# A change to a kernel

A Trainium2 kernel in raw Bass. Each change is traced through the code before it is run; then its result is given, and at the end why.

## The reference

~~~python
import numpy as np
import jax
import jax.numpy as jnp
def _softmax(x, axis=-1):
    return jax.nn.softmax(x, axis=axis)
def _gelu(x):
    return jax.nn.gelu(x, approximate=True)
def _silu(x):
    return jax.nn.silu(x)
def _sigmoid(x):
    return jax.nn.sigmoid(x)
def _layernorm(x, axis=-1, eps=1e-05):
    m = jnp.mean(x, axis=axis, keepdims=True)
    v = jnp.var(x, axis=axis, keepdims=True)
    return (x - m) / jnp.sqrt(v + eps)
def _scatter_add(tgt, idx, src, axis=0):
    return tgt.at[idx].add(src)
def _segment_sum(src, seg, n):
    return jax.ops.segment_sum(src, seg, n)
kernel_name = 'mk_adaln_d1_jaxref_r8_cde214'
def setup_inputs(seed: int=0):
    np.random.seed(seed)
    _w = jnp.asarray
    def _L0_attn_setup():
        import math
        import jax, jax.numpy as jnp
        import numpy as np
        N_HEADS = 16
        D_EMBED = 128
        key = jax.random.key(seed)
        ks = jax.random.split(key, 5)
        b, l, d = (2, 256, D_EMBED)
        return {'x': jax.random.normal(ks[0], (b, l, d), dtype=jnp.float32), 'w_in': jax.random.normal(ks[1], (3 * d, d), dtype=jnp.float32) * 0.02, 'b_in': jax.random.normal(ks[2], (3 * d,), dtype=jnp.float32) * 0.02, 'w_out': jax.random.normal(ks[3], (d, d), dtype=jnp.float32) * 0.02, 'b_out': jax.random.normal(ks[4], (d,), dtype=jnp.float32) * 0.02}
    _L0_attn_in = _L0_attn_setup()
    def _L0_ffn_setup():
        import jax, jax.numpy as jnp
        import numpy as np
        B, S, D, E, F = (2, 256, 128, 14, 256)
        key = jax.random.key(seed)
        k = jax.random.split(key, 4)
        h = jax.random.normal(k[0], (B, S, D), dtype=jnp.float32)
        router_w = jax.random.normal(k[1], (D, E), dtype=jnp.float32) * 0.02
        w1 = jax.random.uniform(k[2], (E, D, F), dtype=jnp.float32, minval=-1.0, maxval=1.0) * float(np.sqrt(6.0 / D))
        w2 = jax.random.uniform(k[3], (E, F, D), dtype=jnp.float32, minval=-1.0, maxval=1.0) * float(np.sqrt(6.0 / F))
        b1 = jnp.zeros((E, F), dtype=jnp.float32)
        b2 = jnp.zeros((E, D), dtype=jnp.float32)
        return {'h': h, 'router_w': router_w, 'w1': w1, 'b1': b1, 'w2': w2, 'b2': b2}
    _L0_ffn_in = _L0_ffn_setup()
    _L0_c = _w((lambda *s: np.random.randn(*s).astype(np.float32) * 0.05)(32, 128))
    _L0_wmod = _w((lambda *s: np.random.randn(*s).astype(np.float32) * 0.05)(128, 6 * 128) * 128 ** (-0.5))
    _d = {'L0_attn_x': _L0_attn_in['x'], 'L0_attn_w_in': _L0_attn_in['w_in'], 'L0_attn_b_in': _L0_attn_in['b_in'], 'L0_attn_w_out': _L0_attn_in['w_out'], 'L0_attn_b_out': _L0_attn_in['b_out'], 'L0_ffn_router_w': _L0_ffn_in['router_w'], 'L0_ffn_w1': _L0_ffn_in['w1'], 'L0_ffn_b1': _L0_ffn_in['b1'], 'L0_ffn_w2': _L0_ffn_in['w2'], 'L0_ffn_b2': _L0_ffn_in['b2'], 'L0_c': _L0_c, 'L0_wmod': _L0_wmod}
    _x0 = _d['L0_attn_x']
    _d['L0_attn_x'] = jax.random.normal(jax.random.fold_in(jax.random.key(seed), 1), (32, 256, 128), dtype=_x0.dtype)
    del _x0
    return _d
def reference(L0_attn_x, L0_attn_w_in, L0_attn_b_in, L0_attn_w_out, L0_attn_b_out, L0_ffn_router_w, L0_ffn_w1, L0_ffn_b1, L0_ffn_w2, L0_ffn_b2, L0_c, L0_wmod):
    def _L0_attn_ref(x, w_in, b_in, w_out, b_out):
        import math
        import jax, jax.numpy as jnp
        import numpy as np
        N_HEADS = 16
        D_EMBED = 128
        b, l, d = x.shape
        h = N_HEADS
        scale = 1.0 / math.sqrt(d // h)
        x_proj = (x @ w_in.T + b_in).reshape(b, l, h, -1)
        q, k, v = jnp.split(x_proj, 3, axis=-1)
        att = jnp.einsum('blhd,bmhd->blmh', q, k) * scale
        att = jax.nn.softmax(att, axis=2)
        opt = jnp.einsum('blmh,blhd->blhd', att, v).reshape(b, l, d)
        return opt @ w_out.T + b_out
    def _L0_ffn_ref(h, router_w, w1, b1, w2, b2):
        import jax, jax.numpy as jnp
        import numpy as np
        B, S, D, E, F = (2, 256, 128, 14, 256)
        Bb, Ss, Dd = h.shape
        x = h.reshape(-1, Dd)
        logits = x @ router_w
        assignments = jnp.argmax(logits, axis=-1)
        probs = jax.nn.softmax(logits, axis=-1)
        weights = jnp.take_along_axis(probs, assignments[:, None], axis=1)[:, 0]
        hid = jnp.einsum('nd,edf->nef', x, w1) + b1
        hid = jax.nn.gelu(hid, approximate=False)
        all_out = jnp.einsum('nef,efd->ned', hid, w2) + b2
        sel = jnp.take_along_axis(all_out, assignments[:, None, None], axis=1)[:, 0, :]
        moe_out = (sel * weights[:, None]).reshape(Bb, Ss, Dd)
        return moe_out
    x = L0_attn_x
    mod = (_silu(L0_c) @ L0_wmod).reshape(L0_c.shape[0], 6, 1, -1)
    sa, ca, ga, sb, cb, gb = (mod[:, 0], mod[:, 1], mod[:, 2], mod[:, 3], mod[:, 4], mod[:, 5])
    ga = (2 * (ga >= 0) - 1) * jnp.maximum(jnp.abs(ga), 0.25)
    gb = (2 * (gb >= 0) - 1) * jnp.maximum(jnp.abs(gb), 0.25)
    h = _layernorm(x, axis=-1) * (1 + ca) + sa
    x = x + ga * _L0_attn_ref(h, L0_attn_w_in, L0_attn_b_in, L0_attn_w_out, L0_attn_b_out)
    h = _layernorm(x, axis=-1) * (1 + cb) + sb
    x = x + gb * _L0_ffn_ref(h, L0_ffn_router_w, L0_ffn_w1, L0_ffn_b1, L0_ffn_w2, L0_ffn_b2)
    return x
_drawn_inputs = setup_inputs
def setup_inputs(seed=0):
    import zlib
    import numpy as np
    out = dict(_drawn_inputs(seed))
    spreads = {'L0_ffn_b1': (0.0, 2.0), 'L0_ffn_b2': (0.0, 2.0)}
    factors = {'L0_attn_w_in': 4.175, 'L0_attn_b_in': 8.0, 'L0_attn_w_out': 4.152, 'L0_attn_b_out': 8.0}
    for name, (base, spread) in spreads.items():
        noise = np.random.default_rng([zlib.crc32(name.encode()), seed]).standard_normal(out[name].shape)
        drawn = base * np.exp(spread * noise) if base else spread * noise
        out[name] = jnp.asarray(drawn.astype(out[name].dtype))
    for name, factor in factors.items():
        out[name] = (out[name] * factor).astype(out[name].dtype)
    return out
~~~

## The kernel

This version passes the check below. Parts that the changes do not touch are left out, as marked.

~~~python
from contextlib import ExitStack
import concourse.bass as bass
from concourse import mybir
from concourse.alu_op_type import AluOpType as ALU
F32 = mybir.dt.float32
BF16 = mybir.dt.bfloat16
I32 = mybir.dt.int32
ACT = mybir.ActivationFunctionType
AX_X = mybir.AxisListType.X
ds = bass.ds
P = 128
D = 128
B = 32
L = 256
LT = L // P
T = B * LT
NTOK = B * L
H = 16
DH = D // H
E = 14
F = 256
FH = F // P
SCALE = float(DH) ** -0.5
# ... lines 24 to 27 left out
assert PAIRS * 4 == LT * H
Q_PART = [0, 1, 2, 0, 1, 0]
K_PART = [0, 0, 0, 1, 1, 2]
COMBOS = len(Q_PART)
# ... lines 32 to 38 stand in the diff
NT = T + E - 1
TURNS = NT // SLOTS
AT_W1, AT_W2, AT_OUT = 2, 4, 5
BUFS = 4
W1X = F + FH
X_CHUNKS = [(0, 1), (1, 2), (2, 4), (4, 8), (8, B)]
MODROWS = 5
MOD_GA, MOD_BIAS, MOD_SCALE, MOD_SHIFT, MOD_GB = range(MODROWS)
def need(eng, sem, value):
    if isinstance(value, int) and value <= 0:
        return
    eng.wait_ge(sem, value)
class Steps:
    def __init__(self, eng, sem, held):
        self.eng, self.sem, self.held, self.base, self.n = eng, sem, held, 0, 0
    def then(self, ins):
        self.after(self.did(ins))
# ... lines 56 to 59 left out
    def after(self, n, plain=False):
# ... lines 61 to 71 left out
class Batch:
    def __init__(self, i, k):
        self.i, self.k = i, k
        self.n = k if isinstance(i, int) and i == 0 else TURN * i + k
    def there(self):
        return not isinstance(self.n, int) or 0 <= self.n < B
    def ago(self, j):
        return Batch(self.i, self.k - j)
    def slot(self, ring):
        return self.k % ring
    def earlier(self, ring):
        assert TURN % ring == 0
        if isinstance(self.i, int) and self.i == 0:
            return self.k // ring
        return (TURN // ring) * self.i + self.k // ring
    def done(self, ahead=0):
        if isinstance(self.n, int):
            return min(self.n + 1 + ahead, B)
# ... lines 90 to 95 stand in the diff
    for k in range(PEELED):
        iteration(Batch(0, k))
    turns = (B - PEELED - 4) // TURN
    assert PEELED + 4 + TURN * turns == B
    if before_loop:
        before_loop()
    with eng.Fori(0, turns) as i:
        if steps:
            steps.enter(i, per_turn)
        for n in range(TURN):
            iteration(Batch(i, PEELED + n))
    if steps:
        steps.leave(turns)
    for k in range(PEELED + TURN * turns, B):
        iteration(Batch(0, k))
    drain()
def in_range(j):
    return not isinstance(j, int) or 0 <= j < NT
def over_tiles(eng, step, lag):
# ... lines 115 to 119 left out
    for j in range(TURNS * SLOTS, NT + lag):
        step(j, j % SLOTS, j // SLOTS)
def build_adaln_attention_moe(nc, x, w_qkv, b_qk, b_v, w_out, b_out, router_w, w1x, w2, b2, c_t, wmod,
                              ident, before, expert_row, first_row, tile_numbers, token_numbers, out):
    with ExitStack() as ctx:
        def sb(name, shape, dt=F32):
            return ctx.enter_context(nc.sbuf_tensor(name, shape, dt))
        def ps(name, shape, dt=F32):
            return ctx.enter_context(nc.psum_tensor(name, shape, dt))
        def sem(name):
            return ctx.enter_context(nc.semaphore(name))
        def dram(name, shape, dt=F32):
            return nc.dram_tensor(name, shape, dt, kind="Internal").ap()
        mod_rows = dram("mod_rows", (B, MODROWS * D))
        parts_dram = dram("parts_dram", (2, 2, 3, P, L), BF16)
        table = dram("table", (PAD_AT + P, ROW))
# ... lines 136 to 147 left out
        b_out_s = sb("b_out_s", [B, D])
# ... lines 149 to 152 left out
        expert_s = sb("expert_s", [P, 3, E])
        c_s = sb("c_s", [P, B])
        silu_s = sb("silu_s", [P, 3, B])
        wmod_s = sb("wmod_s", [P, 6 * D])
        mod_s = sb("mod_s", [B, 6 * D])
        rows_out = sb("rows_out", [B, MODROWS, D])
        mod_tmp = sb("mod_tmp", [B, 3, 2 * D])
        shift_a = sb("shift_a", [P, B])
# ... lines 161 to 169 stand in the diff
        k_stack = [sb(f"k_stack{p}", [P, HALF, L], BF16) for p in range(2)]
        bn1 = sb("bn1", [P, LT, 6])
        bn2 = sb("bn2", [P, LT, 6])
        mv = sb("mv", [P, 2, LT, 2])
# ... lines 174 to 177 left out
        h_t = [sb(f"h_t{r}", [P, L]) for r in range(TURN)]
# ... lines 179 to 186 left out
        mod_b = [sb(f"mod_b{r}", [P, MODROWS, D]) for r in range(TURN)]
# ... lines 188 to 191 left out
        rows = [sb(f"rows{r}", [P, LT, ROW]) for r in range(3)]
        top = sb("top", [P, LT])
        below = sb("below", [P, LT, E])
        exp_l = sb("exp_l", [P, LT, E])
# ... lines 196 to 200 left out
        place_i = [sb(f"place_i{r}", [P, LT], I32) for r in range(3)]
        next_row = sb("next_row", [P, E])
        token_id = sb("token_id", [P, LT], I32)
        count_f = sb("count_f", [P, 8, E])
        count_i = sb("count_i", [P, 2, E], I32)
# ... lines 206 to 218 stand in the diff
        hid = sb("hid", [P, BUFS, FH, P])
        y_biased_s = sb("y_biased_s", [P, 2, D])
        y_gated_s = sb("y_gated_s", [P, 2, D])
        out_s = [out_room[:, s, :] for s in range(SLOTS)]
# ... lines 223 to 235 left out
        map_out = [side_a[0:1, n * NT:n * NT + NT] for n in range(2)]
# ... lines 237 to 244 left out
        x_loaded = [sem(f"x_loaded{n}") for n in range(len(X_CHUNKS))]
# ... lines 246 to 253 left out
        mod_b_loaded = [sem(f"mod_b_loaded{r}") for r in range(TURN)]
        pad_set = sem("pad_set")
        pad_stored = sem("pad_stored")
# ... lines 257 to 292 left out
        expl_ready = sem("expl_ready")
        hot_ready = sem("hot_ready")
        ranked = sem("ranked")
        counted = sem("counted")
        placed = sem("placed")
# ... lines 298 to 308 stand in the diff
        w1_ready = sem("w1_ready")
        hid_done = sem("hid_done")
        hid_ready = sem("hid_ready")
        y_done = sem("y_done")
# ... lines 313 to 321 left out
        def load_many(eng, row, at, n, low, high):
            return nc.values_load_multi_w_load_instructions(
                row[0:1, ds(at, n)], (eng.engine,), min_val=low, max_val=high,
                skip_runtime_bounds_check_because="counts and experts are bounded by the shapes")[1]
        def split_by(eng, steps, b):
            eng.wait_ge(qk_ready, b.done())
# ... lines 328 to 330 left out
            steps.then(eng.tensor_copy(parts[:, p, :, 0, :], qk[:, :, :]))
            steps.then(eng.tensor_tensor(rest[:, :, :], qk[:, :, :], parts[:, p, :, 0, :], ALU.subtract))
            steps.plain()
            steps.then(eng.tensor_copy(parts[:, p, :, 1, :], rest[:, :, :]))
            eng.tensor_tensor(parts[:, p, :, 2, :], rest[:, :, :], parts[:, p, :, 1, :], ALU.subtract).then_inc(parts_ready, 1)
        def load_stacks_by(eng, p, sides):
            for side in sides:
                to, part_of = ((q_stack, Q_PART), (k_stack, K_PART))[side]
                for n, part in enumerate(part_of):
                    src = parts_dram[p, side, part].rearrange("(c g) t -> c (g t)", g=HALF)
                    eng.dma_start(to[p][n:P:ROWS, :, :].rearrange("c g t -> c (g t)"), src).then_inc(stacked[p], 16)
        @block.sync
        def _(sp):
            steps = Steps(sp, sp_held, sp_held)
            sp.dma_start(c_s[:, :], c_t).then_inc(c_loaded, 16)
            def load_x(n):
                t = slice(LT * X_CHUNKS[n][0], LT * X_CHUNKS[n][1])
                sp.dma_start(x_s[:, t, :], x_tiles[:, t, :]).then_inc(x_loaded[n], 16)
            load_x(0)
            sp.dma_start(w_qkv_s[:, :, :], w_qkv).then_inc(w_qk_loaded, 16)
            load_x(1)
            sp.dma_start(w_out_s[:, :], w_out).then_inc(w_in_loaded, 16)
            sp.dma_start(b_out_s[:, :], b_out.broadcast_to([B, D])).then_inc(w_in_loaded, 16)
            sp.dma_start(router_s[:, :], router_w).then_inc(w_in_loaded, 16)
            load_x(2)
            def store_parts(b):
                p = b.slot(2)
                sp.wait_ge(parts_ready, b.done())
                sp.dma_start(parts_dram[p].rearrange("q s r t -> r (q s) t"),
# ... lines 360 to 365 stand in the diff
            store_parts(Batch(0, 1))
            load_stacks_by(sp, 1, (0, 1))
            sp.wait_ge(mod_ready, 1)
# ... lines 369 to 374 stand in the diff
                if b.ago(-2).there():
# ... lines 376 to 391 stand in the diff
                need(sp, out_stored[s], 16 * turn)
                sp.dma_start(rows_in[s][:, :], table[ds(rows_of_turn[s], P), :]).then_inc(rows_loaded[s], 16)
            rows_of_turn = []
            over_tiles(sp, load, 0)
            for s in range(SLOTS):
                sp.wait_ge(out_stored[s], 16 * len(range(s, NT, SLOTS)))
        @block.gpsimd
        def _(pool):
            steps = Steps(pool, pool_steps, pool_held)
            pool.memset(ones_s[:, :], 1.0).then_inc(consts_set, 1)
            pool.memset(minus_half[:, :], -0.5).then_inc(consts_set, 1)
# ... lines 403 to 410 stand in the diff
            def mod_row(b, r):
                return mod_b[b.slot(TURN)][:, r:r + 1, :].broadcast_to([P, LT, D])
            def root(count):
                pool.wait_ge(stats, count)
                var = mv[:, :, :, 1:2].rearrange("p k t o -> p (k t o)")
                steps.then(pool.tensor_tensor(rstd[:, 0, :], var, eps_s[:, :], ALU.add))
                pool.tensor_tensor(rstd[:, 1, :], rstd[:, 0, :], minus_half[:, :], ALU.pow).then_inc(rstd_ready, 1)
            def normalise_x(b):
                x_b = x_s[:, ds(LT * b.n, LT), :]
                pool.tensor_tensor(centred1[:, :, :], x_b, mv[:, 0, :, 0:1].broadcast_to([P, LT, D]), ALU.subtract).then_inc(centred, 1)
                pool.wait_ge(rstd_ready, b.n + 1)
                pool.wait_ge(centred, b.done())
                root_of = rstd[:, 1, 0:LT].rearrange("p (t o) -> p t o", o=1).broadcast_to([P, LT, D])
                pool.tensor_tensor(xhat1[b.slot(2)][:, :, :], centred1[:, :, :], root_of, ALU.mult).then_inc(xhat1_ready, 1)
            def attention_rows(b):
                pool.wait_ge(inverted, b.done())
                need(pool, att_turned, b.n)
                def each_head(v):
                    return v.rearrange("p (n o) -> p n o", o=1).broadcast_to([P, LT * H, DH])
                pool.tensor_tensor(att[:, :, :].rearrange("p t (h d) -> p (t h) d", d=DH), each_head(exp_sum[:, b.slot(2), :]),
                                   each_head(inverse[:, :]), ALU.mult).then_inc(att_ready, 1)
            def gate(b):
                pool.wait_ge(mod_b_loaded[b.slot(TURN)], 16 * b.earlier(TURN) + 16)
                need(pool, projected, b.n)
                pool.tensor_tensor(w_gated[:, :], w_out_s[:, :], mod_b[b.slot(TURN)][:, MOD_GA, :], ALU.mult).then_inc(gated, 1)
            def add_bias(b):
                x_b = x_s[:, ds(LT * b.n, LT), :]
                pool.tensor_tensor(x_b, x_b, mod_row(b, MOD_BIAS), ALU.add).then_inc(biased, 1)
            def modulate2(b):
                pool.wait_ge(xhat2_ready, b.done())
                steps.then(pool.tensor_tensor(h_scaled[:, :, :], xhat2[:, :, :], mod_row(b, MOD_SCALE), ALU.mult))
# ... lines 442 to 448 stand in the diff
                                   batch_s[:, :].rearrange("p (t o) -> p t o", o=1), ALU.add)
                steps.then(pool.tensor_tensor(token_id[:, :], token_id[:, :], batch_s[:, :], ALU.add))
# ... lines 451 to 456 stand in the diff
                    pool.indirect_dma_start(table, bass.IndirectOffsetOnAxis(ap=place_i[r][:, t:t + 1], axis=0),
                                            rows[r][:, t, :], None).then_inc(scattered[r], 16)
            for n in range(3):
                root(n + 1)
                normalise_x(Batch(0, n))
            pool.wait_ge(w_in_loaded, 16 * LOADS_IN)
            def load_late(b):
                if b.n == 0:
                    t = slice(LT * X_CHUNKS[4][0], LT * X_CHUNKS[4][1])
                    pool.dma_start(x_s[:, t, :], x_tiles[:, t, :]).then_inc(x_loaded[4], 16)
                if b.n == 1:
                    pool.dma_start(w1x_s[:, :, :], w1x).then_inc(w_moe_loaded, 16)
                if b.n == 2:
# ... lines 470 to 477 stand in the diff
                root(b.n + 4)
                if b.ago(1).there():
                    attention_rows(b.ago(1))
                if b.ago(2).there():
                    modulate2(b.ago(2))
# ... lines 483 to 488 left out
                if b.ago(-3).there():
                    normalise_x(b.ago(-3))
                if b.ago(3).there():
# ... lines 492 to 503 stand in the diff
                scatter(last)
            over_batches(pool, iteration, drain, steps, TURN * STEPS_POOL)
            def store(j, s, turn):
                pool.wait_ge(out_ready, j + 1)
                steps.plain()
                pool.indirect_dma_start(out_rows, bass.IndirectOffsetOnAxis(ap=rows_in[s][:, ID:ROW].bitcast(I32), axis=0),
# ... lines 510 to 512 left out
        def _(act):
# ... lines 514 to 529 left out
            def take_att(b):
                act.wait_ge(att_turned, b.done())
                need(act, opt_t_ready, b.n)
                act.copy(att_t[:, :], att_p).then_inc(att_t_ready, 1)
            def router_exp(b):
                act.wait_ge(below_ready, b.done())
                act.activation(exp_l[:, :, :], below[:, :, :], ACT.Exp).then_inc(expl_ready, 1)
            def iteration(b):
# ... lines 538 to 542 left out
                        take_att(b.ago(1))
            def drain():
                last = Batch(0, B - 1)
                router_exp(last.ago(2))
# ... lines 547 to 552 stand in the diff
            act.dma_start(before_f[:, :], before).then_inc(w_in_loaded, 16)
            act.dma_start(expert_s[:, :, :], expert_row.broadcast_to([P, 3 * E])).then_inc(w_in_loaded, 16)
            act.dma_start(tile_no[:, :], tile_numbers).then_inc(w_in_loaded, 16)
            act.dma_start(token_id[:, :], token_numbers).then_inc(w_in_loaded, 16)
            act.dma_start(next_row[:, :], first_row.broadcast_to([P, E])).then_inc(w_in_loaded, 16)
# ... lines 558 to 560 left out
            over_batches(act, iteration, drain)
            def gelu(j, s, turn):
# ... lines 563 to 566 left out
                if in_range(j - AT_W1):
# ... lines 568 to 570 left out
                    for f in range(FH):
                        last = act.activation(hid[:, k % BUFS, f, :], hidden[k % 2][:, f * P:f * P + P], ACT.Gelu,
# ... lines 573 to 576 left out
        def _(pe):
# ... lines 578 to 580 left out
            for n in range(2):
                last = pe.matmul(scores[:, 1, n * 512:n * 512 + B], wmod_s[:, n * D:n * D + D], silu, start=True, stop=True)
# ... lines 583 to 586 left out
            def turn_x(b):
                pe.wait_ge(xhat1_ready, b.done())
# ... lines 589 to 593 left out
            def project_q(b):
                pe.wait_ge(h_ready, b.done())
# ... lines 596 to 598 left out
            def project_k(b):
                pe.matmul(side_b[:, L:2 * L], w_qk_s[:, 1, :], h_t[b.slot(TURN)][:, :], start=True, stop=True).then_inc(qk_done, 1)
            def score(b, i):
# ... lines 602 to 606 left out
                for j in range(2):
                    for e in range(2):
                        r = slice(64 * e, 64 * e + 64)
                        at = e * 512 + j * L
# ... lines 611 to 613 left out
            def turn_att(b):
                pe.wait_ge(att_ready, b.done())
                pe.wait_ge(h_ready, b.done(3))
# ... lines 617 to 621 left out
            def project_v(b):
                pe.wait_ge(att_t_ready, b.done())
                pe.matmul(v_p, w_qkv_s[:, 2, :], h_t[b.slot(TURN)][:, :], start=True, stop=True).then_inc(v_done, 1)
            def project_out(b):
                pe.wait_ge(opt_t_ready, b.done())
                pe.wait_ge(gated, b.done())
# ... lines 628 to 630 left out
            def turn_h2(b):
                pe.wait_ge(h2_ready, b.done())
                pe.wait_ge(qk_ready, b.done(4))
                if not b.ago(-4).there():
                    need(pe, counted, b.n)
                for t in range(LT):
                    last = pe.transpose(h2_turn[:, t * P:t * P + P], rows[b.slot(3)][:, t, H2:H2 + D], ident_s[:, :])
                last.then_inc(h2_turned, 1)
            def route(b):
                pe.wait_ge(h2_t_ready, b.done())
                for t in range(LT):
                    last = pe.matmul(logit_p[:, t * E:t * E + E], h2_t[:, t * P:t * P + P], router_s[:, :], start=True, stop=True)
                last.then_inc(logits_done, 1)
            def rank(b):
                pe.wait_ge(hot_ready, b.done())
# ... lines 646 to 657 left out
            def iteration(b):
# ... lines 659 to 677 left out
                if b.ago(2).there():
                    turn_h2(b.ago(2))
                if b.ago(1).there():
                    project_v(b.ago(1))
                score(b, 7)
                if b.ago(2).there():
                    route(b.ago(2))
            def drain():
# ... lines 686 to 696 stand in the diff
                rank(last)
            over_batches(pe, iteration, drain)
            pe.wait_ge(map_set, 1)
            for n in range(2):
                last = pe.matmul(map_out[n], map_f[:, 3 + n:4 + n], ident_s[0:NT, 0:NT], start=True, stop=True)
            last.then_inc(map_turned, 1)
            pe.wait_ge(map_ready, 1)
            pe.wait_ge(w_moe_loaded, 48)
            experts = []
            def tile(j, s, turn):
                if s == 0:
                    experts[:] = load_many(pe, expert_late, SLOTS * turn, SLOTS, 0, E - 1)
                if in_range(j):
                    pe.wait_ge(rows_loaded[s], 16 * turn + 16)
                    need(pe, x_t_ready, j - 1)
                    pe.transpose(turned[s % 2], rows_in[s][:, H2:H2 + D], ident_s[:, :]).then_inc(x_turned, 1)
# ... lines 713 to 731 left out
        def _(dve):
# ... lines 733 to 739 left out
            dve.tensor_tensor(silu_s[:, 2, :], c_s[:, :], silu_s[:, 1, :], ALU.mult).then_inc(silu_done, 1)
# ... lines 741 to 749 left out
            def stats_x(b):
                if isinstance(b.n, int):
                    dve.wait_ge(x_loaded[next(n for n, c in enumerate(X_CHUNKS) if c[0] <= b.n < c[1])], 16)
                sums_of_rows(lambda t: x_row(b, t), bn1, "x")
            def stats_x2(b):
                dve.wait_ge(x2_ready, b.done())
                steps.plain()
                sums_of_rows(lambda t: x2_row(b, t), bn2, "rows")
            def means(of_x, of_rows, taken=0):
                if of_x:
                    need(dve, xhat1_ready, taken)
                    steps.after(step["x"], plain=True)
                    for t in range(LT):
                        last = dve.bn_aggr(mv[:, 0, t, :], bn1[:, t, :])
                if of_rows:
                    steps.after(step["rows"], plain=True)
                    for t in range(LT):
                        last = dve.bn_aggr(mv[:, 1, t, :], bn2[:, t, :])
                last.then_inc(stats, 1)
            def normalise_x2(b, count):
                dve.wait_ge(rstd_ready, count)
                need(dve, h2_ready, b.n)
                for t in range(LT):
                    last = dve.tensor_scalar(xhat2[:, t, :], x2_row(b, t), mv[:, 1, t, 0:1], rstd[:, 1, LT + t:LT + t + 1],
                                             ALU.subtract, ALU.mult)
                last.then_inc(xhat2_ready, 1)
            def make_h(b):
                dve.wait_ge(xhat1_turned, b.done())
                dve.tensor_scalar(h_t[b.slot(TURN)][:, :], xhat_p, scale_a[:, ds(b.n, 1)], shift_a[:, ds(b.n, 1)],
                                  ALU.mult, ALU.add).then_inc(h_ready, 1)
            def take_qk(b):
                dve.wait_ge(qk_done, b.done())
                need(dve, parts_ready, b.n)
                dve.tensor_tensor(qk[:, :, :], side_b[:, :].rearrange("p (s t) -> p s t", s=2),
                                  b_qk_s[:, :].rearrange("p (s o) -> p s o", o=1).broadcast_to([P, 2, L]), ALU.add).then_inc(qk_ready, 1)
            def row_max(b, i):
                dve.wait_ge(scored, PAIRS * b.n + i + 1)
                t, g = i // 4, i % 4 * 2
                to = neg_max[:, b.slot(2), t * H:t * H + H].rearrange("p (e g) -> p e g", e=2)[:, :, g:g + 2]
                dve.tensor_reduce(to, scores[:, (PAIRS * b.k + i) % RING, :].rearrange("p (e j m) -> p e j m", e=2, j=2),
                                  AX_X, ALU.max, negate=True).then_inc(maxed, 1)
            def invert_sums(b):
                dve.wait_ge(exped, PAIRS * b.n + PAIRS)
                need(dve, att_ready, b.n)
                dve.reciprocal(inverse[:, :], exp_sum[:, b.slot(2), :]).then_inc(inverted, 1)
            def weigh_values(b):
                dve.wait_ge(v_done, b.done())
                dve.scalar_tensor_tensor(out=opt_t[:, :], in0=v_p, scalar=b_v_s[:, 0:1], in1=att_t[:, :],
                                         op0=ALU.add, op1=ALU.mult).then_inc(opt_t_ready, 1)
            def take_h2(b):
                dve.wait_ge(h2_turned, b.done())
                need(dve, logits_done, b.n)
                dve.tensor_copy(h2_t[:, :], h2_turn).then_inc(h2_t_ready, 1)
            def residual(b):
                dve.wait_ge(projected, b.done())
                dve.wait_ge(biased, b.done())
                r = b.slot(3)
                need(dve, scattered[r], 16 * LT * b.earlier(3))
                dve.tensor_tensor(rows[r][:, :, X2:X2 + D], x2_p.rearrange("p (t d) -> p t d", t=LT),
                                  x_s[:, ds(LT * b.n, LT), :], ALU.add).then_inc(x2_ready, 1)
# ... lines 810 to 814 left out
            def highest(b):
                dve.wait_ge(logits_done, b.done())
                step["top"] = steps.did(dve.tensor_reduce(top[:, :], logits, AX_X, ALU.max))
            def compare(b):
                steps.after(step["top"])
                dve.tensor_tensor(below[:, :, :], logits, bcast(top[:, :]), ALU.subtract).then_inc(below_ready, 1)
            def candidates(b):
                dve.wait_ge(below_ready, b.done())
# ... lines 823 to 830 left out
            def find_place(b):
                dve.wait_ge(ranked, b.done())
                step["place"] = steps.did(dve.tensor_tensor(place[:, 0], rank_p[:, 0:LT * E].rearrange("p (t e) -> p t e", t=LT),
                                                            per_tile(next_row[:, :]), ALU.add))
            def own_place(b):
                steps.after(step["place"])
                dve.tensor_tensor(next_row[:, :], next_row[:, :], total_p, ALU.add).then_inc(counted, 1)
                step["own"] = steps.did(dve.tensor_tensor(place[:, 1], place[:, 0], one_hot[:, 0:LT, :], ALU.mult))
            def note_place(b):
                steps.after(step["own"])
                dve.tensor_reduce(place_i[b.slot(3)][:, :], place[:, 1], AX_X, ALU.max).then_inc(placed, 1)
            def weigh(b):
                dve.wait_ge(expl_ready, b.done())
                step["weight"] = steps.did(dve.tensor_reduce(weight[:, 0, :], exp_l[:, :, :], AX_X, ALU.add))
            def invert_weight(b):
                steps.after(step["weight"])
                need(dve, weighted, b.n)
                dve.reciprocal(weight[:, 1, :], weight[:, 0, :]).then_inc(weighed, 1)
# ... lines 849 to 853 left out
            dve.tensor_scalar(b_qk_s[:, 0:1], b_qk_s[:, 0:1], SCALE, None, ALU.mult).then_inc(weights_scaled, 1)
            for n in range(2):
                dve.tensor_scalar(w_qk_s[:, n, :].rearrange("p (e d g) -> p e d g", e=2, d=DH),
                                  w_qkv_s[:, n, :].rearrange("p (e g d) -> p e d g", e=2, g=HALF),
                                  (SCALE, 1.0)[n], None, ALU.mult).then_inc(weights_scaled, 1)
# ... lines 859 to 870 left out
            def take_mod():
                dve.wait_ge(mod_done, 2)
                for n in range(2):
                    dve.tensor_copy(mod_s[:, n * 3 * D:(n + 1) * 3 * D], scores[0:B, 0, n * 512:n * 512 + 3 * D]).then_inc(mod_taken, 1)
            def modulate():
                dve.wait_ge(mod_taken, 2)
                for n, chunk in enumerate((2, 5)):
                    g = mod_s[:, chunk * D:chunk * D + D]
                    w = slice(n * D, n * D + D)
                    steps.then(dve.tensor_scalar(mod_tmp[:, 0, w], g, 0.0, 2.0, ALU.is_ge, ALU.mult))
                    steps.then(dve.tensor_scalar(mod_tmp[:, 1, w], g, -1.0, None, ALU.mult))
                    steps.then(dve.tensor_tensor(mod_tmp[:, 2, w], mod_tmp[:, 1, w], g, ALU.max))
                    steps.then(dve.tensor_scalar(mod_tmp[:, 1, w], mod_tmp[:, 2, w], 0.25, None, ALU.max))
                    steps.then(dve.tensor_scalar(mod_tmp[:, 2, w], mod_tmp[:, 0, w], -1.0, None, ALU.add))
                    steps.then(dve.tensor_tensor(rows_out[:, (0, 4)[n], :], mod_tmp[:, 1, w], mod_tmp[:, 2, w], ALU.mult))
                dve.tensor_tensor(rows_out[:, 1, :], rows_out[:, 0, :], b_out_s[:, :], ALU.mult)
                dve.tensor_scalar(rows_out[:, 2, :], mod_s[:, 4 * D:5 * D], 1.0, None, ALU.add)
# ... lines 888 to 893 left out
            means(True, False)
            dve.wait_ge(w_in_loaded, 16 * LOADS_IN)
            modulate()
# ... lines 897 to 902 stand in the diff
                if routed.there():
                    highest(routed)
                if fresh.there():
# ... lines 906 to 914 left out
                if norm.there():
                    residual(norm)
                    stats_x2(norm)
                row_max(b, 2)
                if fresh.there() or norm.there():
                    means(fresh.there(), norm.there(), b.n + 3)
# ... lines 921 to 927 left out
                if norm.there():
                    normalise_x2(norm, b.n + 4)
                if tail.there():
                    invert_sums(tail)
                if routed.there():
                    weigh(routed)
                    invert_weight(routed)
# ... lines 935 to 938 left out
                row_max(b, 6)
                if norm.there():
                    take_h2(norm)
# ... lines 942 to 947 stand in the diff
                highest(routed)
                compare(routed)
                candidates(routed)
# ... lines 951 to 980 stand in the diff
                highest(last)
                compare(last)
# ... lines 983 to 1023 stand in the diff
            dve.tensor_scalar(tile_row[:, 0:NT], map_out[1], float(PAD_AT), None, ALU.add).then_inc(map_ready, 1)
            dve.wait_ge(map_ready, 1)
            dve.wait_ge(w_moe_loaded, 48)
            now, late = [], []
            def tile(j, s, turn):
                if s == 0:
                    now[:] = load_many(dve, expert_now, SLOTS * turn, SLOTS, 0, E - 1)
                    late[:] = load_many(dve, expert_late, SLOTS * turn, SLOTS, 0, E - 1)
                n, k = j - AT_W2, (s - AT_W2) % SLOTS
                if in_range(n):
                    dve.wait_ge(y_done, n + 1)
                    dve.tensor_tensor(y_biased_s[:, k % 2, :], expert_out[k % 2],
                                      b2_s[:, ds(late[s], 1), :].rearrange("p o d -> p (o d)"), ALU.add).then_inc(y_biased, 1)
                if in_range(j):
                    need(dve, hid_ready, j - BUFS + 1)
                    dve.tensor_copy(w1_e[:, s % BUFS, :], w1x_s[:, ds(now[s], 1), :].rearrange("p o f -> p (o f)")).then_inc(w1_ready, 1)
                if in_range(n):
                    dve.wait_ge(y_biased, n + 1)
                    dve.tensor_tensor(y_gated_s[:, k % 2, :], y_biased_s[:, k % 2, :], rows_in[k][:, GW:GW + D],
                                      ALU.mult).then_inc(y_gated, 1)
                n, k = j - AT_OUT, (s - AT_OUT) % SLOTS
                if in_range(n):
                    dve.wait_ge(y_gated, n + 1)
                    dve.tensor_tensor(out_s[k][:, :], y_gated_s[:, k % 2, :], rows_in[k][:, X2:X2 + D], ALU.add).then_inc(out_ready, 1)
# ... lines 1048 to 1090 left out
~~~

## The check

Each version is built for the chip and then run in the instruction-level simulator with its race detector on. The run must end, and the outputs must be finite and agree with the reference within bounds. A version can fail by a data race, a semaphore race, a deadlock, NaN or inf, wrong values, a read of memory that it has not written, or a refusal by the build. The simulator fills memory that was never written with NaN and refuses most reads of bytes that still belong to an earlier tile.

## Change 1, to the kernel above

~~~diff
--- before.py
+++ after.py
@@ -32,7 +32,7 @@
 ROWS = 8
 ROOM = NTOK + P
 PAD_AT = E * ROOM
-H2, X2, GW, ID = 0, D, 2 * D, 3 * D
+X2, GW, H2, ID = 0, D, 2 * D, 3 * D
 ROW = 3 * D + 1
 NO_TOKEN = float(1 << 20)
 SLOTS = 16
@@ -90,6 +90,7 @@
         return self.n + 1 + ahead
 PEELED = 4
 TURN = 6
+PADS_AT = {0: range(0, 5), 1: range(5, 10), 2: range(10, E + 1)}
 STEPS_POOL = 6
 STEPS_DVE = 8
 def over_batches(eng, iteration, drain, steps=None, per_turn=0, before_loop=None):
@@ -161,9 +162,9 @@
         scale_a = sb("scale_a", [P, B])
         minus_half = sb("minus_half", [P, 2 * LT])
         eps_s = sb("eps_s", [P, 2 * LT])
-        zero_s = sb("zero_s", [P, 2])
+        gelu_first = sb("gelu_first", [P, 2])
         batch_s = sb("batch_s", [P, LT], I32)
-        pad_tile = sb("pad_tile", [P, ROW])
+        pad_tile = sb("pad_tile", [P, ROW - H2])
         x_s = sb("x_s", [P, T, D])
         out_room = sb("out_room", [P, SLOTS, D])
         q_stack = [sb(f"q_stack{p}", [P, HALF, L], BF16) for p in range(2)]
@@ -206,13 +207,14 @@
         tile_no = sb("tile_no", [NT, 2])
         x_room = x_s[:, :, :].rearrange("p t d -> p (t d)")
         in_expert = sb("in_expert", [NT, 3, E])
+        below_it = sb("below_it", [NT, E, E])
+        tiles_below = sb("tiles_below", [NT, E, E])
         sums_of = sb("sums_of", [NT, 3, E])
         map_p = sb("map_p", [NT, 3, E])
         map_f = sb("map_f", [NT, 5])
         expert_now = sb("expert_now", [1, (TURNS + 2) * SLOTS], I32)
         expert_late = sb("expert_late", [1, (TURNS + 2) * SLOTS], I32)
         tile_row = sb("tile_row", [1, (TURNS + 1) * SLOTS], I32)
-        end_row = sb("end_row", [1, 16], I32)
         rows_in = [x_room[:, s * ROW:s * ROW + ROW] for s in range(SLOTS)]
         x_t = sb("x_t", [P, BUFS, P])
         w1_e = sb("w1_e", [P, BUFS, W1X])
@@ -298,11 +300,9 @@
         weighed = sem("weighed")
         weighted = sem("weighted")
         scattered = [sem(f"scattered{r}") for r in range(3)]
-        ends_ready = sem("ends_ready")
         map_set = sem("map_set")
         map_turned = sem("map_turned")
         map_ready = sem("map_ready")
-        tails_padded = sem("tails_padded")
         rows_loaded = [sem(f"rows_loaded{s}") for s in range(SLOTS)]
         x_turned = sem("x_turned")
         x_t_ready = sem("x_t_ready")
@@ -360,6 +360,7 @@
                              parts[:, p].rearrange("r q s t -> r (q s) t")).then_inc(parts_stored, 16)
                 sp.wait_ge(parts_stored, 16 * b.n + 16)
                 steps.plain()
+            sp.wait_ge(pad_set, 2)
             sp.wait_ge(stacks_set, 4)
             store_parts(Batch(0, 0))
             load_stacks_by(sp, 0, (0,))
@@ -369,6 +370,9 @@
             sp.dma_start(mod_rows, rows_out[:, :, :].rearrange("b r d -> b (r d)")).then_inc(mod_stored, 16)
             load_x(3)
             sp.wait_ge(mod_stored, 16)
+            def pad_front(b):
+                for e in PADS_AT.get(b.n, ()) if isinstance(b.n, int) else ():
+                    sp.dma_start(table[ROOM * e:ROOM * e + P, H2:ROW], pad_tile[:, :]).then_inc(pad_stored, 16)
             def iteration(b):
                 r = b.slot(TURN)
                 sp.dma_start(mod_b[r][:, :, :], mod_rows[ds(b.n, 1), :].broadcast_to([P, MODROWS * D])).then_inc(mod_b_loaded[r], 16)
@@ -376,16 +380,11 @@
                     store_parts(b.ago(-2))
                     sp.wait_ge(scored, PAIRS * b.n + PAIRS)
                     load_stacks_by(sp, b.slot(2), (0, 1))
+                pad_front(b)
             over_batches(sp, iteration, lambda: None)
-            sp.wait_ge(ends_ready, 1)
-            sp.wait_ge(pad_stored, 16)
-            ends = load_many(sp, end_row, 0, E, 0, E * ROOM)
-            for e in range(E):
-                sp.dma_start(table[ds(ends[e], P), :], pad_tile[:, :]).then_inc(tails_padded, 16)
+            sp.wait_ge(map_ready, 1)
             for r in range(3):
                 sp.wait_ge(scattered[r], 16 * LT * len(range(r, B, 3)))
-            sp.wait_ge(tails_padded, 16 * E)
-            sp.wait_ge(map_ready, 1)
             def load(j, s, turn):
                 if s == 0:
                     rows_of_turn[:] = load_many(sp, tile_row, SLOTS * turn, SLOTS, 0, PAD_AT)
@@ -403,8 +402,8 @@
             pool.memset(eps_s[:, :], EPS).then_inc(consts_set, 1)
             pool.memset(one_hot[:, :, :], 0.0).then_inc(consts_set, 1)
             pool.memset(batch_s[:, :], L).then_inc(consts_set, 1)
-            pool.memset(pad_tile[:, 0:ID], 0.0).then_inc(pad_set, 1)
-            pool.memset(pad_tile[:, ID:ROW].bitcast(I32), int(NO_TOKEN)).then_inc(pad_set, 1)
+            pool.memset(pad_tile[:, 0:ID - H2], 0.0).then_inc(pad_set, 1)
+            pool.memset(pad_tile[:, ID - H2:ROW - H2].bitcast(I32), int(NO_TOKEN)).then_inc(pad_set, 1)
             for stack in (q_stack[1], k_stack[1]):
                 pool.memset(stack[:, :, :], 0.0).then_inc(stacks_set, 1)
             pool.wait_ge(consts_set, SETS)
@@ -442,7 +441,6 @@
                 pool.tensor_tensor(rows[b.slot(3)][:, :, H2:H2 + D], h_scaled[:, :, :], mod_row(b, MOD_SHIFT),
                                    ALU.add).then_inc(h2_ready, 1)
             def scatter(b):
-                pool.wait_ge(placed, b.done())
                 pool.wait_ge(weighed, b.done())
                 r = b.slot(3)
                 pool.tensor_tensor(rows[r][:, :, ID:ROW].bitcast(I32), token_id[:, :].rearrange("p (t o) -> p t o", o=1),
@@ -451,6 +449,9 @@
                 pool.tensor_tensor(rows[r][:, :, GW:GW + D], mod_row(b, MOD_GB),
                                    weight[:, 1, :].rearrange("p (t o) -> p t o", o=1).broadcast_to([P, LT, D]),
                                    ALU.mult).then_inc(weighted, 1)
+                if isinstance(b.n, int) and b.n == 0:
+                    pool.wait_ge(pad_stored, 16 * (E + 1))
+                pool.wait_ge(placed, b.done())
                 pool.wait_ge(weighted, b.done())
                 steps.plain()
                 for t in range(LT):
@@ -470,8 +471,6 @@
                     pool.dma_start(w2_s[:, :, :, :], w2).then_inc(w_moe_loaded, 16)
                 if b.n == 3:
                     pool.dma_start(b2_s[:, :, :], b2.broadcast_to([P, E * D])).then_inc(w_moe_loaded, 16)
-                    pool.wait_ge(pad_set, 2)
-                    pool.dma_start(table[PAD_AT:PAD_AT + P, :], pad_tile[:, :]).then_inc(pad_stored, 16)
             def iteration(b):
                 if isinstance(b.n, int):
                     load_late(b)
@@ -492,12 +491,12 @@
                     scatter(b.ago(3))
             def drain():
                 last = Batch(0, B - 1)
+                root(B + 4)
+                modulate2(last.ago(1))
                 attention_rows(last)
                 gate(last)
                 add_bias(last)
-                root(B + 4)
                 scatter(last.ago(2))
-                modulate2(last.ago(1))
                 root(B + 5)
                 modulate2(last)
                 scatter(last.ago(1))
@@ -547,6 +546,8 @@
                 take_att(last)
                 router_exp(last.ago(1))
                 router_exp(last)
+                act.wait_ge(expl_ready, B)
+                act.activation(gelu_first[:, :], exp_l[:, 0, 0:2], ACT.Gelu)
             act.wait_ge(b_qk_turned, 32)
             act.dma_start(b_qk_s[:, :], b_qk_dram).then_inc(w_qk_loaded, 16)
             act.dma_start(b_v_s[:, :], b_v.rearrange("o d -> d o")).then_inc(w_qk_loaded, 16)
@@ -686,11 +687,11 @@
                 last = Batch(0, B - 1)
                 project_out(last.ago(1))
                 rank(last.ago(2))
+                turn_h2(last.ago(1))
                 turn_att(last)
+                route(last.ago(1))
                 project_v(last)
-                turn_h2(last.ago(1))
                 project_out(last)
-                route(last.ago(1))
                 rank(last.ago(1))
                 turn_h2(last)
                 route(last)
@@ -897,6 +898,16 @@
             dve.wait_ge(xhat1_ready, 3)
             steps.plain()
             dve.tensor_copy(before_s[:, :], before_f[:, :])
+            dve.tensor_scalar(next_row[:, :], next_row[:, :], float(P), None, ALU.add)
+            def prepare_map():
+                e_row = expert_s[0:NT, 1, :]
+                of_e = e_row.rearrange("p (e o) -> p e o", o=1).broadcast_to([NT, E, E])
+                than_e = e_row.rearrange("p (o e) -> p o e", o=1).broadcast_to([NT, E, E])
+                dve.tensor_tensor(below_it[:, :, :], of_e, than_e, ALU.is_gt)
+                dve.memset(sums_of[:, 0, :], 1.0)
+                steps.then(dve.tensor_copy(sums_of[:, 1, :], e_row))
+                for v in (expert_now, expert_late, tile_row):
+                    steps.then(dve.memset(v[:, :], 0))
             def iteration(b):
                 ahead, fresh = b.ago(-2), b.ago(-3)
                 tail, norm, routed = b.ago(1), b.ago(2), b.ago(3)
@@ -942,6 +953,9 @@
                 if tail.there():
                     weigh_values(tail)
                 row_max(b, 7)
+            def before_loop():
+                dve.wait_ge(x_loaded[4], 16)
+                prepare_map()
             def drain():
                 last = Batch(0, B - 1)
                 routed = last.ago(2)
@@ -951,30 +965,30 @@
                 choose(routed)
                 mark(routed)
                 norm = last.ago(1)
-                invert_sums(last)
                 residual(norm)
                 stats_x2(norm)
                 means(False, True)
                 find_place(routed)
                 own_place(routed)
                 note_place(routed)
+                normalise_x2(norm, B + 4)
+                invert_sums(last)
                 weigh(routed)
                 invert_weight(routed)
-                normalise_x2(norm, B + 4)
+                take_h2(norm)
                 weigh_values(last)
-                take_h2(norm)
-                residual(last)
-                stats_x2(last)
-                means(False, True)
                 highest(norm)
                 compare(norm)
                 candidates(norm)
                 choose(norm)
                 mark(norm)
-                normalise_x2(last, B + 5)
+                residual(last)
+                stats_x2(last)
+                means(False, True)
                 find_place(norm)
                 own_place(norm)
                 note_place(norm)
+                normalise_x2(last, B + 5)
                 weigh(norm)
                 invert_weight(norm)
                 take_h2(last)
@@ -983,41 +997,32 @@
                 candidates(last)
                 choose(last)
                 mark(last)
+                weigh(last)
+                invert_weight(last)
                 find_place(last)
                 own_place(last)
                 note_place(last)
-                weigh(last)
-                invert_weight(last)
-            over_batches(dve, iteration, drain, steps, TURN * STEPS_DVE, lambda: dve.wait_ge(x_loaded[4], 16))
+            over_batches(dve, iteration, drain, steps, TURN * STEPS_DVE, before_loop)
             first_e = expert_s[:, 2, :]
             dve.wait_ge(counted, B)
-            dve.tensor_copy(end_row[:, 0:E], next_row[0:1, :]).then_inc(ends_ready, 1)
-            steps.then(dve.tensor_tensor(count_f[:, 0, :], next_row[:, :], first_e, ALU.subtract))
-            steps.then(dve.tensor_scalar(count_i[:, 0, :], count_f[:, 0, :], float(P - 1), None, ALU.add))
+            steps.then(dve.scalar_tensor_tensor(out=count_i[:, 0, :], in0=next_row[:, :], scalar=float(P - 1 - P), in1=first_e,
+                                                op0=ALU.add, op1=ALU.subtract))
             steps.then(dve.tensor_scalar(count_i[:, 1, :], count_i[:, 0, :], P.bit_length() - 1, None, ALU.arith_shift_right))
-            steps.then(dve.tensor_copy(count_f[:, 2, :], count_i[:, 1, :]))
-            at, shift = 2, 1
-            while shift < E:
-                to = {2: 3, 3: 4, 4: 3}[at]
-                dve.tensor_copy(count_f[:, to, 0:shift], count_f[:, at, 0:shift])
-                steps.then(dve.tensor_tensor(count_f[:, to, shift:E], count_f[:, at, shift:E], count_f[:, at, 0:E - shift], ALU.add))
-                at, shift = to, 2 * shift
-            steps.then(dve.tensor_tensor(count_f[:, 5, :], count_f[:, at, :], count_f[:, 2, :], ALU.subtract))
-            steps.then(dve.tensor_scalar(count_f[:, 6, :], count_f[:, 5, :], -float(P), None, ALU.mult))
-            dve.tensor_tensor(sums_of[:, 2, :], count_f[0:NT, 6, :], first_e[0:NT], ALU.add)
-            dve.memset(sums_of[:, 0, :], 1.0)
-            dve.tensor_copy(sums_of[:, 1, :], expert_s[0:NT, 1, :])
-            tile = tile_no[:, 1:2].broadcast_to([NT, E])
-            dve.tensor_tensor(in_expert[:, 0, :], tile, count_f[0:NT, 5, :], ALU.is_ge)
-            steps.then(dve.tensor_tensor(in_expert[:, 1, :], tile, count_f[0:NT, at, :], ALU.is_ge))
+            steps.then(dve.tensor_copy(count_f[:, 0, :], count_i[:, 1, :]))
+            tiles = count_f[0:NT, 0, :].rearrange("p (o e) -> p o e", o=1).broadcast_to([NT, E, E])
+            steps.then(dve.tensor_tensor(tiles_below[:, :, :], below_it[:, :, :], tiles, ALU.mult))
+            steps.then(dve.tensor_reduce(count_f[0:NT, 1, :], tiles_below[:, :, :], AX_X, ALU.add))
+            steps.then(dve.tensor_tensor(count_f[0:NT, 2, :], count_f[0:NT, 1, :], count_f[0:NT, 0, :], ALU.add))
+            dve.scalar_tensor_tensor(out=sums_of[:, 2, :], in0=count_f[0:NT, 2, :], scalar=-float(P), in1=next_row[0:NT, :],
+                                     op0=ALU.mult, op1=ALU.add)
+            tile = tile_no[:, 1:2].rearrange("p (a o) -> p a o", o=1).broadcast_to([NT, 2, E])
+            steps.then(dve.tensor_tensor(in_expert[:, 0:2, :], tile, count_f[0:NT, 1:3, :], ALU.is_ge))
             steps.then(dve.tensor_tensor(in_expert[:, 2, :], in_expert[:, 0, :], in_expert[:, 1, :], ALU.subtract))
             steps.then(dve.tensor_tensor(map_p[:, :, :], in_expert[:, 2:3, :].broadcast_to([NT, 3, E]), sums_of[:, :, :], ALU.mult))
             steps.then(dve.tensor_reduce(map_f[:, 0:3], map_p[:, :, :], AX_X, ALU.add))
             dve.tensor_copy(map_f[:, 3:4], map_f[:, 1:2])
-            steps.then(dve.tensor_tensor(map_p[:, 0, 0:1], tile_no[:, 0:1], map_f[:, 0:1], ALU.mult))
-            dve.tensor_tensor(map_f[:, 4:5], map_p[:, 0, 0:1], map_f[:, 2:3], ALU.add).then_inc(map_set, 1)
-            for v in (expert_now, expert_late, tile_row):
-                steps.then(dve.memset(v[:, :], 0))
+            dve.scalar_tensor_tensor(out=map_f[:, 4:5], in0=map_f[:, 0:1], scalar=tile_no[:, 0:1], in1=map_f[:, 2:3],
+                                     op0=ALU.mult, op1=ALU.add).then_inc(map_set, 1)
             dve.wait_ge(map_turned, 1)
             dve.tensor_copy(expert_now[:, 0:NT], map_out[0])
             dve.tensor_copy(expert_late[:, AT_W2:NT + AT_W2], map_out[0])
~~~

### Trace

1. Hunks in order.
 - Row layout: `X2, GW, H2, ID = 0, D, 2 * D, 3 * D`, so X2 is 0..127, GW 128..255, H2 256..383, ID 384.
 - `PADS_AT` is new: 5+5+5 pad stores.
 - `zero_s` becomes `gelu_first`. `pad_tile` shrinks to `[P, 129]`.
 - `below_it` and `tiles_below` are added. `end_row`, `ends_ready` and `tails_padded` go.
 - SP waits on `pad_set`, stores pads in iterations 0 to 2, and loses the tail stores.
 - Pool: pad memsets are re-indexed, the `placed` wait moves, `pad_stored` is awaited before the first scatter, the PAD_AT store goes, and the drain is reordered.
 - ACT adds a Gelu activation. The PE drain is reordered.
 - DVE: `next_row` gains P, `prepare_map` runs before the loop, the drain is reordered, and the map arithmetic is new.

2. Space. The new maps add 2·14·14·4 = 1568 bytes per partition; `pad_tile` gives back 256·4 = 1024 and `end_row` 64. Growth is about 480 bytes, and the total cannot be formed.

3. Row geometry. ROOM = 8192+128 = 8320 and PAD_AT = 116480. Expert e starts at 8320e; tokens now start 128 rows later. The end is at most start+128+8192, exactly the room. `count_i` gets next_row − 1 − first = count+127, and the shift by 7 gives ceil(count/128). `below_it[e,e']` is e > e', so `count_f[1]` is the exclusive prefix and `count_f[2]` the inclusive one. For tile j the base is 128j + next_row − 128·inclusive. For count = 130 the two tiles start at start+2 and start+130, and the latter ends at start+258 = next_row. The first tile therefore reads rows start+2..start+127 as pads. The range is inside the pad block for every count, so the arithmetic closes.

4. Map operands. `in_expert[:, 0:2, :]` is tile ≥ exclusive, tile ≥ inclusive; the difference marks the owner. The final `scalar_tensor_tensor` is map_f[0]·tile_no[0] + map_f[2], the same expression as the two removed instructions. All operands start at partition 0, are fp32, or are int32 with values below 2^24. The Trainium skill's VectorE page asks for a wait on a same-engine read after write: `count_i`, `count_f`, `tiles_below` each go through `steps.then`. `sums_of[2]` is followed by two stepped instructions before `map_p` reads it. Closed.

5. `prepare_map`. `expert_s` is covered by `dve.wait_ge(w_in_loaded, 16 * LOADS_IN)`. `sums_of`, `expert_now`, `expert_late` and `tile_row` have their own buffers and no reader until the end. The added steps precede `steps.enter`; the body of `enter` is left out. No step was added inside the loop, so `TURN * STEPS_DVE` keeps its meaning. The unstepped `next_row` addition is many awaited DVE steps ahead of `find_place(0)`.

6. Pad stores against scatters. SP stores e = 0..4, 5..9 and 10..14, 15 in all, each adding 16: 240 = `16 * (E + 1)`. Does the Pool wait deadlock? It falls in `scatter(0)`, Pool iteration 3. SP iteration 2 needs `parts_ready` for batch 4 and `scored` for batch 2, both from iteration 2 work; neither needs Pool past iteration 3's scatter. The full total is awaited, so shared increments are harmless. Table loads follow `scattered`, which follows `pad_stored`. Ordered.

7. `placed` now follows the ID and GW writes. Those writes need the slot's former scatter to be over: `residual` waits `scattered[r]`, and `weighed` for that batch comes later on DVE. `place_i` is read only by the indirect DMA, after `placed`. Closed.

8. Drain, waits. DVE: `mark(29)`, `residual(30)`, places of 29, `normalise_x2(30, B + 4)`. Pool supplies `root(B + 4)` first, and `modulate2(30)` follows `xhat2_ready`. DVE `invert_sums(31)` frees `attention_rows(31)`. PE `turn_h2(30)` needs `counted` 30, given by `own_place(29)`. PE `turn_att(31)` needs Pool; `route(30)` needs `take_h2(30)`, which stands ahead of `weigh_values(31)`; `project_v(31)` then supplies the latter. `turn_h2(31)` needs `counted` 31, from `own_place(30)`, after `residual(31)` and `project_out(31)`. No cycle.

9. Drain, PSUM. `rank(30)` may run beside `residual(31)`, and `project_out(31)` beside `highest(30)`; the old drain already overlaps the same kinds of pair one batch earlier. `turn_att(31)` may now write while DVE reads `h2_turn`, and `route(30)` while ACT reads `att_p`. Whether those share banks is decided by lines left out. This stays open.

10. ACT. `gelu_first` reads `exp_l` after `expl_ready` reaches B, so the source is complete and finite. Closed.

11. Contents of the pads. The store is `table[ROOM * e:ROOM * e + P, H2:ROW]`, only columns 256..384. Who writes columns 0..255 of those rows? Scatters put tokens at start+128 and beyond, and the removed stores were the only ones to fill pad rows from column 0. Nobody writes them now, nor columns 0..255 of PAD_AT..PAD_AT+127. Yet the load is `rows_in[s][:, :], table[ds(rows_of_turn[s], P), :]`, all 385 columns. Any expert count that is not a multiple of 128 takes such rows, and so does every unused tile.

12. Following it: DRAM never written is NaN. The load carries NaN into `rows_in[k][:, GW:GW + D]` of pad partitions. `y_gated_s = y_biased_s * rows_in[GW]` gives NaN, and `out_s` adds another. H2 is zero, so the transpose and matmuls do not mix NaN into real tokens. The final scatter uses ID = 1<<20, outside the tokens, so those rows appear to be dropped and the stored output would stay finite. The result hangs on whether NaN in intermediates is tolerated. The check names reads of unwritten memory as a failure, and the old full-width pad avoided them.

13. Weighing. Places, counts and waits hold up. The possible PSUM overlap rests on unseen bank assignments. The unwritten X2 and GW columns are read on every schedule, and the DVE multiply yields NaN even though no real output row should receive it. The forecast is a failure by NaN on the way, with a substantial chance that only outputs are tested and the version passes.

Verdict before the run: it produces NaN or inf (chance of passing: 48 in 100).

### Result

The version produced NaN or inf.

~~~text
NonfiniteError: table has 15104 nan elements, 30.649350649350648%
~~~

## Trying a fix

Step 11 found it. The message's percentage gives 49280 elements, one 128 by 385 tile load; 15104 is 59 pad rows times the 256 unwritten X2 and GW columns. A repair must fill those columns in all 15 pad blocks, so `pad_tile` and its stores regain full width.

~~~diff
--- before.py
+++ after.py
@@ -165,5 +165,5 @@
         gelu_first = sb("gelu_first", [P, 2])
         batch_s = sb("batch_s", [P, LT], I32)
-        pad_tile = sb("pad_tile", [P, ROW - H2])
+        pad_tile = sb("pad_tile", [P, ROW])
         x_s = sb("x_s", [P, T, D])
         out_room = sb("out_room", [P, SLOTS, D])
@@ -373,5 +373,5 @@
             def pad_front(b):
                 for e in PADS_AT.get(b.n, ()) if isinstance(b.n, int) else ():
-                    sp.dma_start(table[ROOM * e:ROOM * e + P, H2:ROW], pad_tile[:, :]).then_inc(pad_stored, 16)
+                    sp.dma_start(table[ROOM * e:ROOM * e + P, :], pad_tile[:, :]).then_inc(pad_stored, 16)
             def iteration(b):
                 r = b.slot(TURN)
@@ -403,6 +403,6 @@
             pool.memset(one_hot[:, :, :], 0.0).then_inc(consts_set, 1)
             pool.memset(batch_s[:, :], L).then_inc(consts_set, 1)
-            pool.memset(pad_tile[:, 0:ID - H2], 0.0).then_inc(pad_set, 1)
-            pool.memset(pad_tile[:, ID - H2:ROW - H2].bitcast(I32), int(NO_TOKEN)).then_inc(pad_set, 1)
+            pool.memset(pad_tile[:, 0:ID], 0.0).then_inc(pad_set, 1)
+            pool.memset(pad_tile[:, ID:ROW].bitcast(I32), int(NO_TOKEN)).then_inc(pad_set, 1)
             for stack in (q_stack[1], k_stack[1]):
                 pool.memset(stack[:, :, :], 0.0).then_inc(stacks_set, 1)
~~~

All 385 columns of every pad block are written before `pad_stored` reaches 240, so token rows and pad rows a tile loads are finite. The counts of `pad_set` and `pad_stored` stay as they were. `pad_tile` takes 1024 more bytes per partition, likely within the room, though the total is not visible. The larger doubt is the rest of the run, including the PSUM overlap that step 9 left open. Chance of passing: 86 in 100.

The patched version passed the check.

The run confirms that full-width pad stores cure the fault: the missing bytes are really written. The patched version was not run on a chip. The patch gives up the narrow `pad_tile` and its narrow stores, 1024 bytes per partition; the total rested on left-out allocations, and the build accepted it. The new column order stays but no longer serves a partial store. The pass does not prove each other hunk by itself.

## Why change 1 failed

The rule that decides the case is the check's: the simulator fills memory that was never written with NaN, and a version whose DMA load reads such memory as floats fails. Before the change, stores of `pad_tile` at full width to `table[ds(ends[e], P), :]` and at `PAD_AT` protected the 385-column load.

On a chip (not run) the stale values would likely do no harm. X2 and GW enter only elementwise DVE operations on their own partition, the PE transposes only the H2 columns, which are zeroed, and ID = `NO_TOKEN` marks the row for dropping as in the passing kernel. The bounds of that last scatter are left out.

The trace in hindsight. The forecast was right. Steps 11 and 12 decided it and hold. Step 12 followed the NaN on to `y_gated_s`; the message already stops at `table`.

Recounted: growth 1568 − 1024 − 64 = 480 bytes, which the patch raises by 1024 to 1504; 15 stores · 16 = 240; count 130 gives tiles at start+2 and start+130.

Step 12's doubt whether NaN off the output path is tolerated is settled: it is not. The drop of pad rows rested on the left-out scatter lines. Step 9's PSUM doubt rested on left-out bank assignments; the patched version keeps that drain order and drew no simulator objection.

To carry over. When a change narrows the store that fills pad rows, compare its columns with those of every load of these rows. Here the check rejected unwritten columns in the load itself, although the pad rows were meant to be dropped later.
